# A change to a kernel

A Trainium2 kernel in raw Bass. Each change is traced through the code before it is run; then its result is given, and at the end why.

## The inputs

From the reference program:

~~~python
kernel_name = 'mk_perceiver_d2_seqx_r2_d7f2dc'
~~~

The reference program's inputs, by name, type and shape:

~~~text
x: float32 [1, 512, 512]
ctx_1024: float32 [1, 8192, 512]
mask_S2_ik0: int32 [8192]
L0_xattn_qkv_w: float32 [1536, 512]
L0_xattn_proj_w: float32 [512, 512]
L0_xattn_proj_b: float32 [512]
L0_attn_sin: float32 [2048, 32]
L0_attn_cos: float32 [2048, 32]
L0_attn_decay: float32 [16, 2, 1]
L0_attn_Wq: float32 [512, 512]
L0_attn_Wv: float32 [512, 512]
L0_attn_Wo: float32 [512, 512]
L0_attn_Wg: float32 [512, 512]
L0_attn_ln_g: float32 [512]
L0_attn_ln_b: float32 [512]
L0_ffn_w_gate: float32 [1536, 512]
L0_ffn_w_up: float32 [1536, 512]
L0_ffn_w_down: float32 [512, 1536]
L1_xattn_Wq: float32 [512, 512]
L1_xattn_Wkv: float32 [64, 512]
L1_xattn_Wc: float32 [512, 512]
L1_attn_W_in: float32 [2320, 512]
L1_attn_conv_w: float32 [1280, 4]
L1_attn_conv_b: float32 [1280]
L1_attn_dt_bias: float32 [16]
L1_attn_A_log: float32 [16]
L1_attn_D: float32 [16]
L1_attn_norm_w: float32 [1024]
L1_attn_W_out: float32 [512, 1024]
L1_ffn_w1: float32 [2048, 512]
L1_ffn_conv_w: float32 [2048, 1, 3]
L1_ffn_conv_b: float32 [2048]
L1_ffn_w2: float32 [512, 2048]
~~~

## The kernel

This version passes the check below. Parts that the changes do not touch are left out, as marked.

~~~python
from contextlib import ExitStack
import concourse.bass as bass
from concourse import mybir
F32 = mybir.dt.float32
F16 = mybir.dt.float16
BF16 = mybir.dt.bfloat16
I32 = mybir.dt.int32
U32 = mybir.dt.uint32
ALU = mybir.AluOpType
ACT = mybir.ActivationFunctionType
AX = mybir.AxisListType
RMAX = bass.bass_isa.ReduceOp.max
RADD = bass.bass_isa.ReduceOp.add
P = 128
D = 512
DT = D // P
N = 512
NT = N // P
M = 8192
MT = M // P
CH = 4
NCH = MT // CH
PAIRS = NCH // 2
# ... lines 24 to 28 left out
ATT_H = 16
DH = D // ATT_H
# ... lines 31 to 82 left out
def perceiver_kernel(nc, a, out):
    ctx = ExitStack()
    with ctx:
        def sb(name, shape, dt):
            return ctx.enter_context(nc.sbuf_tensor(name, shape, dt))
        def sem(name):
            return ctx.enter_context(nc.semaphore(name))
        X = sb("X", [P, NT, D], F32)
        XN = sb("XN", [P, NT, D], F32)
        XT = sb("XT", [P, DT, N], F32)
        IDENT = sb("IDENT", [P, P], F32)
        ONES = sb("ONES", [P, P], F32)
        MEANW = sb("MEANW", [P, P], F32)
        UPPER = sb("UPPER", [P, P], F32)
        IDENTB = sb("IDENTB", [P, P], BF16)
        FUTUREB = sb("FUTUREB", [P, P], BF16)
        ZROW = sb("ZROW", [1, D], F16)
        MASKI = sb("MASKI", [P, MT], I32)
# ... lines 101 to 107 stand in the diff
        STD = sb("STD", [P, NT], F32)
        RSTD = sb("RSTD", [P, NT], F32)
        COLS = sb("COLS", [P, 64], F32)
        SM = sb("SM", [P, 64], F32)
        arena = sb("arena", [P, 178 * 256], F32)
        PS = ctx.enter_context(nc.psum_tensor("PS", [P, 8, 512], F32))
        def view(at, shape, dt=F32):
            size = 2 if dt in (F16, BF16) else 4
            n = 1
            for s in shape:
                n *= s
            v = arena[:, at // 4:(at + n * size) // 4]
            if dt != F32:
                v = v.bitcast(dt)
            if len(shape) == 1:
                return v
            if len(shape) == 2:
                return v.rearrange("p (a b) -> p a b", a=shape[0])
            return v.rearrange("p (a b c) -> p a b c", a=shape[0], b=shape[1])
# ... lines 127 to 137 stand in the diff
        pool_marks = sem("pool_marks")
        w_in = {i: sem(f"w_in{i}") for i in (0, 1, 3, 4)}
# ... lines 140 to 156 left out
        def settle(eng):
            eng.sem_inc(settled, 1)
        def norm_tile(dve, stage, t):
            n = NT * stage + t + 1
            dve.bn_stats(STATS[:, t, :], X[:, t, :]).then_inc(ln_stats, 1)
# ... lines 162 to 164 left out
            dve.reciprocal(RSTD[:, t:t + 1], STD[:, t:t + 1]).then_inc(ln_rstd, 1)
# ... lines 166 to 168 left out
        def norm_act(act, stage):
            for t in range(NT):
                act.wait_ge(ln_var, NT * stage + t + 1)
                act.activation(STD[:, t:t + 1], MV[:, t, 1:2], ACT.Sqrt, bias=EPSC[:, 0:1]).then_inc(ln_std, 1)
        def add_tile(dve, stage, t, scale=None):
# ... lines 174 to 196 left out
        def transpose_x_act(act, stage):
            for c in range(DT):
                act.wait_ge(xt_psum, DT * stage + c + 1)
                act.copy(XT[:, c, :], PS[:, c, :]).then_inc(xt_ready, 1)
# ... lines 201 to 214 left out
        def split_x_act(act, stage):
            for c in range(DT):
                act.wait_ge(xt_psum, DT * stage + c + 1)
                act.copy(XT_HI[:, c, :], PS[:, c, :]).then_inc(xt_hi, 1)
        def split_x_dve(dve, before):
            for c in range(DT):
                dve.wait_ge(xt_hi, DT * before + c + 1)
                dve.tensor_tensor(XT_LO[:, c, :], PS[:, c, :], XT_HI[:, c, :], ALU.subtract).then_inc(xt_ready, 1)
        ST = view(0, [MT, N])
        CR = view(128 * K, [2, CH, 512])
        CHI = view(144 * K, [2, CH, 512], F16)
        CLO = view(152 * K, [2, CH, 512], F16)
        QHI = view(160 * K, [DT, N], F16)
        QLO = view(164 * K, [DT, N], F16)
        PHI = view(160 * K, [CH, N], F16)
# ... lines 230 to 236 stand in the diff
        PROJT = XN
        WVT = XT
        O = view(0, [NT, D])
        Z = view(8 * K, [DT, D])
        BIAS = view(16 * K, [D])
# ... lines 242 to 250 left out
        s0_scores = sem("s0_scores")
        s0_max = sem("s0_max")
        s0_copied = sem("s0_copied")
        s0_row = [sem("s0_row0"), sem("s0_row1")]
        s0_shift = sem("s0_shift")
        s0_exp = sem("s0_exp")
        s0_p_hi = sem("s0_p_hi")
        s0_p_lo = sem("s0_p_lo")
        s0_sum = sem("s0_sum")
# ... lines 260 to 266 stand in the diff
        ctxT = a["ctxT"]
        ctx_rows = a["ctx"].rearrange("(k j p) c -> k p j c", j=CH, p=P)
        BANKS = 8
        AHEAD_SPLIT = 2
        AHEAD_TILES = CH + 1
        AHEAD_BANK = BANKS
        def s0_sp(sp):
            for h in range(2):
# ... lines 275 to 278 left out
                if h == 0:
                    sp.dma_start(X[:, :, :], a["x"].rearrange("(t p) c -> p t c", p=P)).then_inc(x_in, 16)
            sp.dma_start(MASKI[:, :], a["mask"]).then_inc(small_in, 16)
            sp.wait_ge(pool_marks, POOL_MARK["s0_primed"])
            with sp.Fori(0, PAIRS) as i:
                for b in range(2):
                    sp.wait_ge(s0_hi, i * 2 + b + 1)
                    sp.wait_ge(s0_lo, i * 2 + b + 1)
                    sp.dma_start(CR[:, b], a["ctxT"][i * 2 + b]).then_inc(s0_chunk[b], 16)
            sp.dma_start(WVT[:, :, :], a["wvT0"].rearrange("(t p) c -> p t c", p=P)).then_inc(w_in[0], 16)
            sp.dma_start(PROJT[:, :, :], a["projT0"].rearrange("(t p) c -> p t c", p=P)).then_inc(w_in[0], 16)
            sp.wait_ge(s0_hi, NCH + AHEAD_SPLIT)
# ... lines 291 to 298 stand in the diff
            s1_loads(sp)
            s2_loads(sp)
        def setup_pool(pool, link):
            link(pool.memset(IDENT[:, :], 0.0))
            link(pool.affine_select(out=IDENT[:, :], in_=IDENT[:, :], compare_op=ALU.not_equal, fill=1.0,
# ... lines 304 to 311 left out
            link(pool.memset(MEANW[:, :], 1.0 / D))
            link(pool.memset(EPSC[:, :], EPS))
# ... lines 314 to 322 stand in the diff
            with pool.Fori(0, PAIRS) as i:
                for b in range(2):
                    c = i * 2 + b
                    pool.wait_ge(s0_chunk[b], i * 16 + 16)
                    pool.wait_ge(s0_scores, c * CH + 1)
                    settle(pool)
# ... lines 329 to 351 stand in the diff
                act.wait_ge(s0_wqk_psum, c + 1)
                act.copy(WQK[:, c, :], PS[:, 4 + c, :]).then_inc(s0_wqk, 1)
            transpose_x_act(act, 0)
# ... lines 355 to 377 stand in the diff
                if c:
                    add_round(act, c - 1)
            norm_act(act, 1)
        def s0_dve(dve, link):
# ... lines 382 to 384 left out
            dve.tensor_scalar(MASK[:, :], MASKI[:, :], 0.0, None, ALU.not_equal).then_inc(dve_marks, 1)
            for c in range(DT):
                dve.wait_ge(s0_q_hi, c + 1)
                dve.scalar_tensor_tensor(out=QLO[:, c, :], in0=PS[:, c, :], scalar=Q_SCALE, in1=QHI[:, c, :],
                                         op0=ALU.mult, op1=ALU.subtract).then_inc(s0_q_lo, 1)
            dve.memset(RUNMAX, -3.0e38).then_inc(s0_max, 1)
            with dve.Fori(0, PAIRS) as i:
                for b in range(2):
# ... lines 393 to 421 stand in the diff
                dve.tensor_scalar(O[:, t, :], PS[:, t, :], COLS[:, t:t + 1], None, ALU.mult).then_inc(s0_o, 1)
            for p in range(4):
# ... lines 424 to 430 left out
        def s0_pe(pe):
# ... lines 432 to 449 left out
            with pe.Fori(0, PAIRS) as i:
                for b in range(2):
                    c = i * 2 + b
                    pe.wait_ge(s0_hi, c + 1 + AHEAD_SPLIT)
                    pe.wait_ge(s0_lo, c + 1 + AHEAD_SPLIT)
# ... lines 455 to 460 stand in the diff
                            pe.matmul(bank, CHI[:, b, e, cols], QHI[:, e, :], start=(e == 0), stop=False)
                            pe.matmul(bank, CHI[:, b, e, cols], QLO[:, e, :], start=False, stop=False)
                            ins = pe.matmul(bank, CLO[:, b, e, cols], QHI[:, e, :], start=False,
# ... lines 464 to 477 stand in the diff
                            cols = slice(t * P, (t + 1) * P)
                            pe.matmul(PS[:, t, :], PHI[:, j, cols], CHI[:, b, j, :], start=False, stop=False)
                            pe.matmul(PS[:, t, :], PHI[:, j, cols], CLO[:, b, j, :], start=False, stop=False)
                            ins = pe.matmul(PS[:, t, :], PLO[:, j, cols], CHI[:, b, j, :], start=False, stop=False)
                        ins.then_inc(s0_pv, 1)
            for t in range(NT):
                ins = pe.matmul(PS[:, t, :], ZROW[:, 0:P], ZROW[:, :], start=False, stop=True)
            ins.then_inc(pe_marks, 1)
            pe.wait_ge(s0_sum, MT + 1)
            for t in range(NT):
                ins = pe.matmul(PS[:, 4, t:t + 1], PSUMS[:, t * P:(t + 1) * P], ONES[:, 0:1], start=True, stop=True)
            ins.then_inc(pe_marks, 1)
# ... lines 490 to 526 left out
        def s1_pool(pool, link):
            scale_pieces(pool, 0, 9)
            pool.wait_ge(s1_abs, 8)
            pool.partition_all_reduce(COLS[:, 56:64], COLS[:, 48:56], P, RADD).then_inc(pool_marks, 1)
        def s1_act(act, link):
# ... lines 532 to 535 left out
            for e in range(DT):
                for r in (2 * e, 2 * e + 1):
                    act.wait_ge(raw_in[r % 2], 16 * (r // 2 + 1))
                    act.activation(WABS[:, r % 2, :], WABS[:, r % 2, :], ACT.Abs,
                                   accum_out=COLS[:, 48 + r:49 + r]).then_inc(s1_abs, 1)
# ... lines 541 to 551 left out
            act.wait_ge(pe_marks, PE_MARK["s1_var"])
            act.activation(RSTDB, PS[:, 5, :], ACT.Sqrt, bias=EPSC[:, 0:1]).then_inc(act_marks, 1)
            norm_act(act, 2)
        def s1_dve(dve, link):
            requantise(dve, link, 4)
            dve.wait_ge(w_in[1], 7 * 16)
            for e in range(DT):
                dve.wait_ge(s1_proj, 3 * e + 1)
                dve.tensor_tensor_scan(STATE[:, e, :], LAM[:, e:e + 1].to_broadcast([P, N]), PS[:, (3 * e) % 8, :],
                                       0.0, ALU.mult, ALU.add).then_inc(s1_state, 1)
# ... lines 562 to 567 left out
            dve.wait_ge(pe_marks, PE_MARK["s1_mean"])
            for e in range(DT):
                dve.tensor_tensor(Y[:, e, :], Y[:, e, :], PS[:, 4, :], ALU.subtract).then_inc(s1_cent, 1)
            dve.wait_ge(act_marks, ACT_MARK["s1_std"])
            dve.reciprocal(RSTDB, RSTDB).then_inc(dve_marks, 1)
# ... lines 573 to 750 left out
        def s2_dve(dve, link):
# ... lines 752 to 764 left out
            dve.tensor_reduce(AM[:, 0:1], TILE_MAG[:, 0, 0:NT], AX.X, ALU.max).then_inc(s2_mag, 1)
            scale_of(0)
            link(dve.tensor_scalar(XN[:, :, :], XN[:, :, :], RC[:, 0:1], ROUND, ALU.mult, ALU.add))
            for t in range(NT):
                dve.tensor_scalar(XN[:, t, :], XN[:, t, :], ROUND, SC[:, 0:1], ALU.subtract, ALU.mult).then_inc(ln_xn, 1)
# ... lines 770 to 779 left out
            dve.tensor_reduce(AM[:, 1:2], TILE_MAG[:, 0, :], AX.X, ALU.max).then_inc(s2_mag, 1)
# ... lines 781 to 798 left out
            dve.tensor_reduce(AM[:, 2:3], TILE_MAG[:, 0, 0:SLICES], AX.X, ALU.max).then_inc(s2_mag, 1)
# ... lines 800 to 803 left out
            dve.tensor_reduce(AM[:, 3:4], TILE_MAG[:, 1, :], AX.X, ALU.max).then_inc(s2_mag, 1)
# ... lines 805 to 813 left out
            dve.tensor_reduce(AM[:, 4:5], TILE_MAG[:, 1, 0:SLICES], AX.X, ALU.max).then_inc(s2_mag, 1)
# ... lines 815 to 854 left out
        WV1 = view(96 * K, [DT, P])
        WC1 = view(98 * K, [DT, D])
        CR3 = view(106 * K, [2, CH, 512])
        CHI3 = view(122 * K, [2, CH, 512], F16)
# ... lines 859 to 866 stand in the diff
        IDX8 = view(171 * K, [2, NT, 8], U32)
        TOPV = view(172 * K, [NCH, NT])
        TOPI = view(172 * K + 512, [NCH, NT])
        FROM_END = view(173 * K, [NCH, NT], I32)
# ... lines 871 to 892 stand in the diff
        s3_tern = sem("s3_tern")
        s3_win = [sem("s3_win0"), sem("s3_win1")]
# ... lines 895 to 897 left out
        s3_piece = sem("s3_piece")
# ... lines 899 to 905 stand in the diff
        s3_scores = sem("s3_scores")
# ... lines 907 to 909 left out
        s3_memt_psum = sem("s3_memt_psum")
# ... lines 911 to 923 stand in the diff
            sp.dma_start(WQ1, a["Wq1T"].rearrange("(t p) c -> p t c", p=P)).then_inc(w_in[3], 16)
            sp.dma_start(WK1, a["Wk1T"].rearrange("(t p) c -> p t c", p=P)).then_inc(w_in[3], 16)
            sp.dma_start(WV1, a["Wv1T"].rearrange("(t p) c -> p t c", p=P)).then_inc(w_in[3], 16)
            sp.dma_start(WC1, a["Wc1T"].rearrange("(t p) c -> p t c", p=P)).then_inc(w_in[3], 16)
            sp.wait_ge(pool_marks, POOL_MARK["s3_primed"])
            sp.wait_ge(s2_up_psum, F0T)
            with sp.Fori(0, PAIRS) as i:
# ... lines 931 to 935 left out
                for b in range(2):
                    sp.wait_ge(s3_win_lo, i * 2 + b + 1)
# ... lines 938 to 952 stand in the diff
            pool.sem_inc(s3_clip, 1)
            pool.sem_inc(s3_win_lo, 2)
            pool.sem_inc(s3_scores, AHEAD_TILES)
            pool.sem_inc(s3_idx, AHEAD_BANK)
            pool.sem_inc(pool_marks, 1)
            pool.wait_ge(s2_up_psum, F0T)
            with pool.Fori(0, PAIRS) as i:
                for b in range(2):
# ... lines 961 to 963 left out
                    settle(pool)
                    pool.tensor_scalar(CHI3[:, b], CR3[:, b], 1.0, 0.0, ALU.mult, ALU.add).then_inc(s3_hi, 1)
                    pool.wait_ge(s3_hi, c + 1 + AHEAD_SPLIT)
                    pool.tensor_tensor(CLO3[:, b], CR3[:, b], CHI3[:, b], ALU.subtract).then_inc(s3_lo, 1)
                    pool.wait_ge(s3_win_hi, c + 1)
# ... lines 969 to 993 stand in the diff
                    act.wait_ge(s3_win[b], i * 16 + 16)
                    act.activation(WINRAW[b], WINRAW[b], ACT.Copy, scale=W_UP).then_inc(s3_win_up, 1)
                    act.wait_ge(s3_win_up, c + 1)
                    act.activation(WINH[:, c, :], WINRAW[b], ACT.Copy).then_inc(s3_win_hi, 1)
# ... lines 998 to 1018 stand in the diff
                dve.wait_ge(s3_q_hi, e + 1)
                dve.tensor_tensor(QLO3[:, e, :], PS[:, 4 + e, :], QHI3[:, e, :], ALU.subtract).then_inc(s3_q_lo, 1)
            with dve.Fori(0, PAIRS) as i:
                for b in range(2):
                    c = i * 2 + b
                    for t in range(NT):
                        dve.wait_ge(s3_scores, c * CH + t + 1 + AHEAD_TILES)
# ... lines 1026 to 1032 left out
                    dve.wait_ge(s3_idx, c * CH + CH + AHEAD_BANK)
                    dve.tensor_copy(TOPI[:, c, :], IDX8[:, b, :, 0])
                dve.wait_ge(s3_piece, i * 16 + 16)
                dve.tensor_scalar(TMID, TRAW, W_RECIP[:, bass.ds(i, 1)], 1.0, ALU.mult, ALU.min).then_inc(s3_clip, 1)
                dve.wait_ge(s3_clip, i + 2)
                dve.tensor_scalar(TMID, TMID, -1.0, ROUND, ALU.max, ALU.add).then_inc(s3_whole, 1)
                dve.wait_ge(s3_whole, i + 1)
                dve.tensor_scalar(W12B[:, i, :], TMID, ROUND, None, ALU.subtract).then_inc(s3_tern, 1)
            dve.wait_ge(pool_marks, POOL_MARK["s3_iota"])
            link(dve.tensor_copy(FROM_ENDF, FROM_END))
            link(dve.tensor_reduce(BEST, TOPV.rearrange("p c t -> p t c"), AX.X, ALU.max))
            link(dve.tensor_tensor(TOPI, FROM_ENDF, TOPI, ALU.subtract))
            link(dve.tensor_tensor(TOPV, TOPV, BEST.unsqueeze(1).to_broadcast([P, NCH, NT]), ALU.is_equal))
            link(dve.tensor_tensor(TOPI, TOPI, TOPV, ALU.mult))
# ... lines 1047 to 1084 stand in the diff
        def s3_pe(pe):
            pe.wait_ge(w_in[3], 64)
            for e in range(DT):
                for c in range(DT):
                    if e == 0:
                        pe.wait_ge(xt_ready, DT * 3 + c + 1)
                    ins = pe.matmul(PS[:, 4 + e, :], WQ1[:, c, e * P:(e + 1) * P], XT[:, c, :],
# ... lines 1092 to 1097 stand in the diff
                    pe.wait_ge(s3_hi, c + 1 + AHEAD_SPLIT)
                    pe.wait_ge(s3_lo, c + 1 + AHEAD_SPLIT)
                    for t in range(NT):
                        pe.wait_ge(s3_idx, c * CH + t + 1)
                        bank = PS[:, b * CH + t, :]
# ... lines 1103 to 1109 left out
            pe.wait_ge(s3_idx, MT + AHEAD_BANK)
            keep_warm(pe, 7, 6)
            pe.wait_ge(s3_mem, 16 * NT)
            for c in range(DT):
                for t in range(NT):
                    ins = pe.transpose(PS[:, c, t * P:(t + 1) * P], MEM[:, t, c * P:(c + 1) * P], IDENT[:, :])
                ins.then_inc(s3_memt_psum, 1)
            pe.wait_ge(s3_memt, DT)
            for c in range(DT):
                ins = pe.matmul(PS[:, 4, :], WK1[:, c, :], MEMT[:, c, :], start=(c == 0), stop=(c == DT - 1))
# ... lines 1120 to 1180 stand in the diff
                    ins = pe.matmul(PS[:, 4 + t, :], ATTT[:, c, t * P:(t + 1) * P], WC1[:, c, :],
                                    start=(c == 0), stop=(c == DT - 1))
# ... lines 1183 to 1217 left out
        NLA = view(SMALL + 2304, [NT, SSM_H])
# ... lines 1219 to 1254 left out
        def s4_pool(pool, link):
            pool.wait_ge(x_done, NT * 4)
            pool.memset(XBC[:, :, 0:3], 0.0).then_inc(pool_marks, 1)
            pool.wait_ge(act_marks, ACT_MARK["s4_ela"])
# ... lines 1259 to 1284 left out
        def s4_act(act, link):
# ... lines 1286 to 1305 left out
            for q in range(NT):
                if q:
                    act.wait_ge(s4_intra, q)
                for h in range(SSM_H):
                    act.wait_ge(s4_decay_psum, (SSM_H * q + h) // 4 + 1)
                    ins = act.activation(DECAY[:, h, :], PS[:, 4 + h // 4, (h % 4) * P:(h % 4 + 1) * P], ACT.Exp,
                                         bias=NLA[:, q, h:h + 1])
# ... lines 1313 to 1406 left out
        def s4_pe(pe):
# ... lines 1408 to 1424 left out
            for g in range(2 * NT):
# ... lines 1426 to 1428 left out
                rows, cols = slice(t * P, (t + 1) * P), slice(half * 512, (half + 1) * 512)
# ... lines 1430 to 1486 left out
            for t in range(NT):
                for c in range(IT):
                    rows = slice(t * P, (t + 1) * P)
# ... lines 1490 to 1504 left out
        FCB = view(1 * K, [F1T])
# ... lines 1506 to 1542 left out
        def s5_act(act, link):
# ... lines 1544 to 1548 left out
            for g in range(F1T + 2):
                if g < F1T:
                    act.wait_ge(s5_h, g + 1)
                    act.activation(CO[:, g, :], HT[:, g, 0:N], ACT.Identity, scale=FCW[:, g, 0:1],
                                   bias=FCB[:, g:g + 1]).then_inc(s5_tap0, 1)
# ... lines 1554 to 1687 left out
~~~

## The check

Each version is built for the chip and then run in the instruction-level simulator with its race detector on. The run must end, and the outputs must be finite and agree with the reference within bounds. A version can fail by a data race, a semaphore race, a deadlock, NaN or inf, wrong values, a read of memory that it has not written, or a refusal by the build. The simulator fills memory that was never written with NaN and refuses most reads of bytes that still belong to an earlier tile.

## Change 1, to the kernel above

~~~diff
--- before.py
+++ after.py
@@ -101,7 +101,6 @@
         MASK = sb("MASK", [P, MT], F32)
         W_RECIP = sb("W_RECIP", [P, 8], F32)
         W_MEAN = sb("W_MEAN", [P, 2], F32)
-        MASKC = sb("MASKC", [P, 2, CH], F32)
         EPSC = sb("EPSC", [P, 1], F32)
         STATS = sb("STATS", [P, NT, 6], F32)
         MV = sb("MV", [P, NT, 2], F32)
@@ -127,11 +126,11 @@
         K = 1024
         def marks(*names):
             return {name: n + 1 for n, name in enumerate(names)}
-        PE_MARK = marks("s0_close", "s0_den", "s1_mean", "s1_var", "s4_dt_psum", "s4_sums", "s5_row_psum", "s5_mag_psum", "s5_scale_psum")
-        DVE_MARK = marks("s0_mask", "s1_rstd", "w_scale", "s3_memidx", "s4_dtb", "s4_dta", "s4_sums_read", "s4_la", "s5_xinv", "s5_row", "s5_scale",
+        PE_MARK = marks("s0_turned", "s0_spread", "s0_close", "s0_den", "s1_mean", "s1_var", "s4_dt_psum", "s4_sums", "s5_row_psum", "s5_mag_psum", "s5_scale_psum")
+        DVE_MARK = marks("s0_mask", "s0_colmax", "s1_rstd", "w_scale", "s3_memidx", "s4_dtb", "s4_dta", "s4_sums_read", "s4_la", "s5_xinv", "s5_row", "s5_scale",
                           "s5_out_scale")
-        ACT_MARK = marks("s1_std", "s3_mks_hi", "s4_softplus", "s4_ela", "s4_rms")
-        POOL_MARK = marks("s0_primed", "const_ready", "s1_wall", "s3_primed", "s3_iota", "s3_ones", "s4_pad", "s4_wout", "s5_pad")
+        ACT_MARK = marks("s1_std", "s4_softplus", "s4_ela", "s4_rms")
+        POOL_MARK = marks("s0_primed", "const_ready", "s1_wall", "s3_primed", "s3_iota", "s4_pad", "s4_wout", "s5_pad")
         pe_marks = sem("pe_marks")
         dve_marks = sem("dve_marks")
         act_marks = sem("act_marks")
@@ -230,7 +229,8 @@
         PLO = view(172 * K, [CH, N], F16)
         PSUMS = view(164 * K, [N])
         RUNMAX = view(168 * K, [N])
-        COLMAX = view(170 * K, [N])
+        COLMAX = COLS[:, 4:4 + NT]
+        SPREAD = PS[:, 6, :]
         WQ = view(0, [DT, D])
         WK = view(8 * K, [DT, D])
         WQK = view(16 * K, [DT, D])
@@ -260,7 +260,6 @@
         s0_c_hi = sem("s0_c_hi")
         s0_c_lo = sem("s0_c_lo")
         s0_pv = sem("s0_pv")
-        s0_maskc = sem("s0_maskc")
         s0_o = sem("s0_o")
         s0_z_psum = sem("s0_z_psum")
         s0_z = sem("s0_z")
@@ -291,8 +290,8 @@
             sp.wait_ge(s0_lo, NCH + AHEAD_SPLIT)
             with sp.Fori(0, PAIRS) as i:
                 for b in range(2):
-                    sp.wait_ge(s0_c_hi, (i * 2 + b) * CH + 1)
-                    sp.wait_ge(s0_c_lo, (i * 2 + b) * CH + 1)
+                    sp.wait_ge(s0_c_hi, i * 2 + b + 1)
+                    sp.wait_ge(s0_c_lo, i * 2 + b + 1)
                     sp.dma_start(CR[:, b], ctx_rows[i * 2 + b]).then_inc(s0_row[b], 16)
             sp.wait_ge(pe_marks, PE_MARK["s0_close"])
             sp.dma_start(BIAS, a["projb0"].partition_broadcast(P)).then_inc(small_in, 16)
@@ -314,9 +313,12 @@
             link(pool.memset(ZROW[:, :], 0.0))
             pool.sem_inc(s0_hi, AHEAD_SPLIT)
             pool.sem_inc(s0_lo, AHEAD_SPLIT)
-            for s in (s0_scores, s0_c_hi, s0_c_lo, s0_pv):
+            for s in (s0_c_hi, s0_c_lo):
+                pool.sem_inc(s, AHEAD_SPLIT)
+            for s in (s0_scores, s0_pv):
                 pool.sem_inc(s, AHEAD_TILES)
-            pool.sem_inc(s0_copied, AHEAD_BANK)
+            for s in (s0_copied, s0_max):
+                pool.sem_inc(s, AHEAD_BANK)
             pool.sem_inc(pool_marks, 1)
             pool.sem_inc(pool_marks, 1)
         def s0_pool(pool, link):
@@ -329,23 +331,12 @@
                     pool.tensor_scalar(CHI[:, b], CR[:, b], 1.0, 0.0, ALU.mult, ALU.add).then_inc(s0_hi, 1)
                     pool.wait_ge(s0_hi, c + 1 + AHEAD_SPLIT)
                     pool.tensor_tensor(CLO[:, b], CR[:, b], CHI[:, b], ALU.subtract).then_inc(s0_lo, 1)
-            pool.wait_ge(s0_max, MT + 1)
-            link(pool.partition_all_reduce(COLMAX, RUNMAX, P, RMAX))
-            pool.wait_ge(s0_copied, MT + AHEAD_BANK)
-            pool.wait_ge(dve_marks, DVE_MARK["s0_mask"])
             with pool.Fori(0, PAIRS) as i:
                 for b in range(2):
                     c = i * 2 + b
-                    for j in range(CH):
-                        pool.tensor_tensor(ST[:, c * CH + j, :], ST[:, c * CH + j, :], COLMAX,
-                                           ALU.subtract).then_inc(s0_shift, 1)
-                        if j == 0:
-                            pool.wait_ge(s0_row[b], i * 16 + 16)
-                            pool.wait_ge(s0_maskc, c + 1)
-                            pool.wait_ge(s0_pv, c * CH + 1)
-                            settle(pool)
-                        pool.tensor_scalar(CHI[:, b, j, :], CR[:, b, j, :], MASKC[:, b, j:j + 1], 0.0,
-                                           ALU.mult, ALU.add).then_inc(s0_c_hi, 1)
+                    pool.wait_ge(s0_c_hi, c + 1 + AHEAD_SPLIT)
+                    settle(pool)
+                    pool.tensor_tensor(CLO[:, b], CR[:, b], CHI[:, b], ALU.subtract).then_inc(s0_c_lo, 1)
         def s0_act(act, link):
             norm_act(act, 0)
             for c in range(DT):
@@ -355,23 +346,40 @@
             for c in range(DT):
                 act.wait_ge(s0_q_psum, c + 1)
                 act.activation(QHI[:, c, :], PS[:, c, :], ACT.Copy, scale=Q_SCALE).then_inc(s0_q_hi, 1)
-            with act.Fori(0, PAIRS) as i:
+            def s0_take(c, b):
+                for j in range(CH):
+                    k = c * CH + j
+                    act.wait_ge(s0_scores, k + 1 + AHEAD_TILES)
+                    act.activation(ST[:, k, :], PS[:, b * CH + j, :], ACT.Copy).then_inc(s0_copied, 1)
+            def s0_row_hi(c, b, landed):
+                act.wait_ge(s0_row[b], landed)
+                act.wait_ge(s0_pv, (c - 1) * CH + AHEAD_TILES)
+                act.activation(CHI[:, b], CR[:, b], ACT.Copy).then_inc(s0_c_hi, 1)
+            def s0_weights(c):
+                for j in range(CH):
+                    k = c * CH + j
+                    act.wait_ge(s0_shift, k + 1)
+                    act.activation(ST[:, k, :], ST[:, k, :], ACT.Exp).then_inc(s0_exp, 1)
+                    act.wait_ge(s0_exp, k + 1)
+                    act.wait_ge(s0_pv, k + 2)
+                    settle(act)
+                    act.activation(PHI[:, j, :], ST[:, k, :], ACT.Copy, scale=MASK[:, bass.ds(k, 1)]).then_inc(s0_p_hi, 1)
+            with act.Fori(0, PAIRS - 1) as i:
                 for b in range(2):
-                    for j in range(CH):
-                        k = (i * 2 + b) * CH + j
-                        act.wait_ge(s0_scores, k + 1 + AHEAD_TILES)
-                        act.activation(ST[:, k, :], PS[:, b * CH + j, :], ACT.Copy).then_inc(s0_copied, 1)
-            with act.Fori(0, PAIRS) as i:
+                    s0_take(i * 2 + b, b)
+            s0_take(NCH - 2, 0)
+            act.wait_ge(s0_row[0], 16)
+            act.activation(CHI[:, 0], CR[:, 0], ACT.Copy).then_inc(s0_c_hi, 1)
+            s0_take(NCH - 1, 1)
+            act.wait_ge(s0_row[1], 16)
+            act.activation(CHI[:, 1], CR[:, 1], ACT.Copy).then_inc(s0_c_hi, 1)
+            act.wait_ge(dve_marks, DVE_MARK["s0_mask"])
+            with act.Fori(0, PAIRS - 1) as i:
                 for b in range(2):
-                    c = i * 2 + b
-                    for j in range(CH):
-                        k = c * CH + j
-                        act.wait_ge(s0_shift, k + 1)
-                        act.activation(ST[:, k, :], ST[:, k, :], ACT.Exp).then_inc(s0_exp, 1)
-                        act.wait_ge(s0_exp, k + 1)
-                        act.wait_ge(s0_pv, k + 2)
-                        settle(act)
-                        act.copy(PHI[:, j, :], ST[:, k, :]).then_inc(s0_p_hi, 1)
+                    s0_weights(i * 2 + b)
+                    s0_row_hi(i * 2 + b + 2, b, i * 16 + 32)
+            s0_weights(NCH - 2)
+            s0_weights(NCH - 1)
             for c in range(DT):
                 act.wait_ge(s0_z_psum, c + 1)
                 act.copy(Z[:, c, :], PS[:, c, :]).then_inc(s0_z, 1)
@@ -393,29 +401,35 @@
                     for j in range(CH):
                         k = (i * 2 + b) * CH + j
                         dve.wait_ge(s0_copied, k + 1 + AHEAD_BANK)
-                        dve.wait_ge(s0_max, k + 1)
-                        dve.tensor_tensor(RUNMAX, ST[:, k, :], RUNMAX, ALU.max).then_inc(s0_max, 1)
-            dve.wait_ge(dve_marks, DVE_MARK["s0_mask"])
+                        dve.wait_ge(s0_max, k + 1 + AHEAD_BANK)
+                        settle(dve)
+                        dve.tensor_tensor(RUNMAX, PS[:, b * CH + j, :], RUNMAX, ALU.max).then_inc(s0_max, 1)
+            dve.wait_ge(pe_marks, PE_MARK["s0_turned"])
+            dve.tensor_reduce(COLMAX, PS[:, 5, :].rearrange("p (t c) -> p t c", t=NT), AX.X,
+                              ALU.max).then_inc(dve_marks, 1)
             dve.memset(PSUMS, 0.0).then_inc(s0_sum, 1)
-            with dve.Fori(0, PAIRS) as i:
+            dve.wait_ge(pe_marks, PE_MARK["s0_spread"])
+            def s0_shift_tile(k):
+                dve.tensor_tensor(ST[:, k, :], ST[:, k, :], SPREAD, ALU.subtract).then_inc(s0_shift, 1)
+            def s0_chunk_low(c, ahead):
+                for j in range(CH):
+                    k = c * CH + j
+                    if ahead:
+                        s0_shift_tile(k + CH)
+                    dve.wait_ge(s0_p_hi, k + 1)
+                    dve.wait_ge(s0_pv, k + 2)
+                    settle(dve)
+                    dve.scalar_tensor_tensor(out=PLO[:, j, :], in0=ST[:, k, :], scalar=MASK[:, bass.ds(k, 1)],
+                                             in1=PHI[:, j, :], op0=ALU.mult, op1=ALU.subtract).then_inc(s0_p_lo, 1)
+                    dve.wait_ge(s0_sum, k + 1)
+                    dve.tensor_tensor(PSUMS, PSUMS, ST[:, k, :], ALU.add).then_inc(s0_sum, 1)
+            for j in range(CH):
+                s0_shift_tile(j)
+            with dve.Fori(0, PAIRS - 1) as i:
                 for b in range(2):
-                    c = i * 2 + b
-                    dve.wait_ge(s0_c_lo, c * CH + 1)
-                    dve.tensor_copy(MASKC[:, b, :], MASK[:, bass.ds(c * CH, CH)]).then_inc(s0_maskc, 1)
-                    dve.wait_ge(s0_maskc, c + 1)
-                    dve.wait_ge(s0_pv, c * CH + 1)
-                    for j in range(CH):
-                        k = c * CH + j
-                        dve.wait_ge(s0_c_hi, k + 1 + AHEAD_TILES)
-                        dve.scalar_tensor_tensor(out=CLO[:, b, j, :], in0=CR[:, b, j, :],
-                                                 scalar=MASKC[:, b, j:j + 1], in1=CHI[:, b, j, :],
-                                                 op0=ALU.mult, op1=ALU.subtract).then_inc(s0_c_lo, 1)
-                        dve.wait_ge(s0_p_hi, k + 1)
-                        dve.wait_ge(s0_pv, k + 2)
-                        dve.tensor_tensor(PLO[:, j, :], ST[:, k, :], PHI[:, j, :],
-                                          ALU.subtract).then_inc(s0_p_lo, 1)
-                        dve.wait_ge(s0_sum, k + 1)
-                        dve.tensor_tensor(PSUMS, PSUMS, ST[:, k, :], ALU.add).then_inc(s0_sum, 1)
+                    s0_chunk_low(i * 2 + b, True)
+            s0_chunk_low(NCH - 2, True)
+            s0_chunk_low(NCH - 1, False)
             dve.wait_ge(pe_marks, PE_MARK["s0_den"])
             link(dve.reciprocal(COLS[:, 0:NT], PS[:, 4, 0:NT]))
             for t in range(NT):
@@ -455,6 +469,7 @@
                     for j in range(CH):
                         k = c * CH + j
                         pe.wait_ge(s0_copied, k + 1)
+                        pe.wait_ge(s0_max, k + 2)
                         bank = PS[:, b * CH + j, :]
                         cols = slice(j * P, (j + 1) * P)
                         for e in range(DT):
@@ -464,14 +479,24 @@
                                             stop=(e == DT - 1))
                         ins.then_inc(s0_scores, 1)
             pe.wait_ge(s0_copied, MT + AHEAD_BANK)
+            pe.wait_ge(s0_max, MT + 1 + AHEAD_BANK)
+            for t in range(NT):
+                ins = pe.transpose(PS[:, 5, t * P:(t + 1) * P], RUNMAX[:, t * P:(t + 1) * P], IDENT[:, :])
+            ins.then_inc(pe_marks, 1)
             for t in range(NT):
                 pe.matmul(PS[:, t, :], ZROW[:, 0:P], ZROW[:, :], start=True, stop=False)
+            pe.wait_ge(dve_marks, DVE_MARK["s0_colmax"])
+            for t in range(NT):
+                ins = pe.matmul(SPREAD[:, t * P:(t + 1) * P], COLMAX[:, t:t + 1].to_broadcast([P, P]), IDENT[:, :],
+                                start=True, stop=True)
+            ins.then_inc(pe_marks, 1)
             with pe.Fori(0, PAIRS) as i:
                 for b in range(2):
                     for j in range(CH):
                         k = (i * 2 + b) * CH + j
-                        pe.wait_ge(s0_c_hi, k + 1 + AHEAD_TILES)
-                        pe.wait_ge(s0_c_lo, k + 1 + AHEAD_TILES)
+                        if j == 0:
+                            pe.wait_ge(s0_c_hi, i * 2 + b + 1 + AHEAD_SPLIT)
+                            pe.wait_ge(s0_c_lo, i * 2 + b + 1 + AHEAD_SPLIT)
                         pe.wait_ge(s0_p_hi, k + 1)
                         pe.wait_ge(s0_p_lo, k + 1)
                         for t in range(NT):
@@ -859,8 +884,7 @@
         CLO3 = view(130 * K, [2, CH, 512], F16)
         QHI3 = view(138 * K, [DT, N], F16)
         QLO3 = view(142 * K, [DT, N], F16)
-        QST = view(37 * K, [ATT_H, N], F16)
-        SHIFT = view(146 * K, [DT, 2, N], F16)
+        QS = view(146 * K, [DT, N])
         TRAW = view(154 * K, [2048])
         TMID = view(162 * K, [2048])
         TOP8 = view(170 * K, [2, NT, 8])
@@ -871,22 +895,19 @@
         FROM_ENDF = view(173 * K + 512, [NCH, NT])
         BEST = view(174 * K, [NT])
         MEMIDX = view(174 * K + 64, [NT], U32)
-        NMAX = view(174 * K + 512, [DT, NT, 4])
-        MEM = view(154 * K, [NT, D])
-        MEMT = view(162 * K, [DT, N])
-        MKS = view(170 * K, [N], F16)
-        MVAL = view(171 * K, [NT, DH])
-        PT = view(106 * K, [16, N])
+        NMAX = view(174 * K + 512, [NT * ATT_H])
+        RS3 = view(175 * K, [NT * ATT_H])
+        MEM = view(106 * K, [NT, D])
+        MEMT = view(114 * K, [DT, N])
+        MKT = view(122 * K, [N])
+        MVAL = view(124 * K, [NT, DH])
+        PB = view(126 * K, [6, N])
         ATTT = view(138 * K, [DT, N])
-        DEN = view(154 * K, [N])
+        PTB = view(154 * K, [2, NT, N])
         WINH = view(0, [4 * DT, QP], F16)
         WINL = view(18 * K + 512, [4 * DT, QP], F16)
         WINRAW = [XN[:, 2 * b:2 * b + 2, :].rearrange("p a b -> p (a b)")[:, 0:QP] for b in range(2)]
         UNITS = NT * ATT_H
-        GROUPS = DT
-        PAIRS_G = 2 * NT
-        ENTRIES = GROUPS * (PAIRS_G + 1)
-        MSHIFT = 64.0
         LAG = 4
         s3_clip = sem("s3_clip")
         s3_whole = sem("s3_whole")
@@ -899,7 +920,7 @@
         s3_q_psum = sem("s3_q_psum")
         s3_q_hi = sem("s3_q_hi")
         s3_q_lo = sem("s3_q_lo")
-        s3_qst = sem("s3_qst")
+        s3_qs = sem("s3_qs")
         s3_chunk = [sem("s3_chunk0"), sem("s3_chunk1")]
         s3_hi = sem("s3_hi")
         s3_lo = sem("s3_lo")
@@ -911,13 +932,14 @@
         s3_memt = sem("s3_memt")
         s3_kv_psum = sem("s3_kv_psum")
         s3_kv = sem("s3_kv")
-        s3_entry = sem("s3_entry")
-        s3_taken = [sem("s3_taken_even"), sem("s3_taken_odd")]
-        s3_row_hi = sem("s3_row_hi")
         s3_logits = sem("s3_logits")
+        s3_nmax = sem("s3_nmax")
         s3_p = sem("s3_p")
+        s3_pt_psum = sem("s3_pt_psum")
+        s3_pt = [sem("s3_pt_even"), sem("s3_pt_odd")]
         s3_pv = sem("s3_pv")
-        s3_den = sem("s3_den")
+        s3_rs = sem("s3_rs")
+        s3_pn = sem("s3_pn")
         s3_attt = sem("s3_attt")
         def s3_sp(sp):
             sp.wait_ge(s2_w, PIECES)
@@ -938,15 +960,7 @@
                     sp.dma_start(WINRAW[b], a["WinT"][i * 2 + b]).then_inc(s3_win[b], 16)
                 sp.wait_ge(s3_clip, i + 1)
                 sp.dma_start(TRAW, a["w12"][i]).then_inc(s3_piece, 16)
-            for g in range(GROUPS):
-                e = shift_entry(g)
-                sp.wait_ge(s3_taken[e % 2], e // 2 + 1)
-                for r in range(2):
-                    sp.dma_start(QST[96 + r:97 + r, 4 * g:4 * g + 4, :], SHIFT[0:4, g, r, :]).then_inc(s3_qst, 16)
-            sp.wait_ge(s3_logits, UNITS)
             s4_loads(sp)
-        def shift_entry(g):
-            return g * (PAIRS_G + 1) + PAIRS_G
         def s3_pool(pool, link):
             pool.sem_inc(s3_hi, AHEAD_SPLIT)
             pool.sem_inc(s3_lo, AHEAD_SPLIT)
@@ -969,25 +983,22 @@
                     pool.tensor_tensor(WINL[:, c, :], WINRAW[b], WINH[:, c, :], ALU.subtract).then_inc(s3_win_lo, 1)
             pool.wait_ge(x_done, NT * 3)
             pool.iota(FROM_END, pattern=[[-CH * P, NCH], [0, NT]], base=M, channel_multiplier=0).then_inc(pool_marks, 1)
-            pool.wait_ge(s3_tern, 8)
-            pool.wait_ge(pool_marks, POOL_MARK["s3_iota"])
-            pool.memset(MKS[96:98, :], MSHIFT).then_inc(pool_marks, 1)
             pool.wait_ge(dve_marks, DVE_MARK["s3_memidx"])
             for t in range(NT):
                 pool.indirect_dma_start(out=MEM[:, t, :], out_offset=None, in_=a["ctx"],
                                         in_offset=bass.IndirectOffsetOnAxis(ap=MEMIDX[:, t:t + 1], axis=0)
                                         ).then_inc(s3_mem, 16)
+            for u in range(UNITS):
+                pool.wait_ge(s3_rs, u + 1)
+                pool.tensor_scalar(PB[:, u % 6, :], PB[:, u % 6, :], RS3[:, u:u + 1], 1.0,
+                                   ALU.mult, ALU.mult).then_inc(s3_pn, 1)
         def s3_act(act, link):
             transpose_x_act(act, 3)
             for e in range(DT):
                 act.wait_ge(s3_q_psum, e + 1)
                 act.copy(QHI3[:, e, :], PS[:, 4 + e, :]).then_inc(s3_q_hi, 1)
-            act.wait_ge(s3_q_hi, DT)
-            act.wait_ge(s3_q_lo, DT)
-            stacked = QST.rearrange("p (g j) n -> p j g n", j=4)
-            for r, part in enumerate((QHI3, QLO3, QHI3)):
-                for j in range(4):
-                    act.dma_start(stacked[r * DH:(r + 1) * DH, j], part[j * DH:(j + 1) * DH, :, :]).then_inc(s3_qst, 16)
+                act.wait_ge(s3_q_lo, e + 1)
+                act.activation(QS[:, e, :], PS[:, 4 + e, :], ACT.Copy, scale=float(DH) ** -0.5).then_inc(s3_qs, 1)
             with act.Fori(0, PAIRS) as i:
                 for b in range(2):
                     c = i * 2 + b
@@ -998,21 +1009,28 @@
             for c in range(DT):
                 act.wait_ge(s3_memt_psum, c + 1)
                 act.copy(MEMT[:, c, :], PS[:, c, :]).then_inc(s3_memt, 1)
-            act.wait_ge(s3_kv_psum, 1)
-            act.activation(MKS[0:96, :], PS[0:96, 4, :], ACT.Copy, scale=float(DH) ** -0.5).then_inc(act_marks, 1)
-            def shift_hi(g):
-                e = shift_entry(g)
-                act.wait_ge(s3_entry, e + 1)
-                act.activation(SHIFT[0:4, g, 0, :], PS[0:4, 2 * (e % 2), :], ACT.Copy,
-                               scale=1.0 / MSHIFT).then_inc(s3_row_hi, 1)
-            shift_hi(0)
-            for n in range(UNITS):
-                act.wait_ge(s3_logits, n + 1)
-                if n >= 16:
-                    act.wait_ge(s3_pv, n // 4 - 3)
-                act.activation(PT[:, n % 16, :], PS[:, 4 + n % 2, :], ACT.Exp).then_inc(s3_p, 1)
-                if n % 16 == 10 and n // 16 < GROUPS - 1:
-                    shift_hi(n // 16 + 1)
+            def turn(u):
+                h, t = u // NT, u % NT
+                act.wait_ge(s3_pt_psum, u + 1)
+                if h >= 2:
+                    act.wait_ge(s3_pv, h - 1)
+                act.copy(PTB[:, h % 2, :, t * P:(t + 1) * P],
+                         PS[:, 4 + u % 2, :].rearrange("p (m l) -> p m l", m=NT)).then_inc(s3_pt[1], 1)
+            for u in range(UNITS + LAG):
+                if u < UNITS:
+                    act.wait_ge(s3_nmax, u + 1)
+                    if u >= 6:
+                        act.wait_ge(s3_pt_psum, u - 5)
+                    act.activation(PB[:, u % 6, :], PS[:, u % 4, :], ACT.Exp, bias=NMAX[:, u:u + 1],
+                                   accum_out=RS3[:, u:u + 1]).then_inc(s3_p, 1)
+                if u >= LAG and (u - LAG) % 2:
+                    turn(u - LAG)
+                if u >= LAG + 3 and (u - LAG - 3) % 16 == 15:
+                    g = (u - LAG - 3) // 16
+                    act.wait_ge(s3_pv, 4 * (g + 1))
+                    act.copy(ATTT[:, g, :], PS[:, 6 + g % 2, :]).then_inc(s3_attt, 1)
+            act.wait_ge(s3_pv, ATT_H)
+            act.copy(ATTT[:, DT - 1, :], PS[:, 6 + (DT - 1) % 2, :]).then_inc(s3_attt, 1)
             norm_act(act, 4)
         def s3_dve(dve, link):
             for e in range(DT):
@@ -1047,38 +1065,25 @@
             link(dve.tensor_reduce(BEST, TOPI.rearrange("p c t -> p t c"), AX.X, ALU.max))
             dve.tensor_scalar(MEMIDX, BEST, -1.0, float(M), ALU.mult, ALU.add).then_inc(dve_marks, 1)
             dve.wait_ge(s3_kv_psum, 2)
-            dve.wait_ge(act_marks, ACT_MARK["s3_mks_hi"])
-            dve.scalar_tensor_tensor(out=MKS[64:96, :], in0=PS[64:96, 4, :], scalar=float(DH) ** -0.5,
-                                     in1=MKS[64:96, :], op0=ALU.mult, op1=ALU.subtract).then_inc(s3_kv, 1)
-            dve.tensor_copy(MVAL, PS[:, 5, 0:NT * DH].rearrange("p (a b) -> p a b", a=NT)).then_inc(s3_kv, 1)
-            def take_max(e):
-                g, i = e // (PAIRS_G + 1), e % (PAIRS_G + 1)
-                dve.wait_ge(s3_entry, e + 1)
-                bank = 2 * (e % 2)
-                dve.tensor_reduce(NMAX[:, g, i // 2, 2 * (i % 2):2 * (i % 2) + 2], PS[:, bank:bank + 2, :], AX.X, ALU.max,
-                                  negate=True).then_inc(s3_taken[e % 2], 1)
-            def shift_lo(g):
-                e = shift_entry(g)
-                dve.wait_ge(s3_row_hi, g + 1)
-                dve.scalar_tensor_tensor(out=SHIFT[0:4, g, 1, :], in0=PS[0:4, 2 * (e % 2), :], scalar=1.0 / MSHIFT,
-                                         in1=SHIFT[0:4, g, 0, :], op0=ALU.mult, op1=ALU.subtract
-                                         ).then_inc(s3_taken[e % 2], 1)
-            def weighted(g):
-                dve.wait_ge(s3_pv, 4 * g + 4)
-                dve.reciprocal(DEN, PS[:, 7, :]).then_inc(s3_den, 1)
-                dve.wait_ge(s3_den, g + 1)
-                dve.tensor_tensor(ATTT[:, g, :], PS[:, 6, :], DEN, ALU.mult).then_inc(s3_attt, 1)
-            for e in range(ENTRIES):
-                g, i = e // (PAIRS_G + 1), e % (PAIRS_G + 1)
-                if i < PAIRS_G:
-                    take_max(e)
-                    if g and i == 0:
-                        shift_lo(g - 1)
-                    if g >= 2 and i == 5:
-                        weighted(g - 2)
-            shift_lo(GROUPS - 1)
-            for g in range(GROUPS - 2, GROUPS):
-                weighted(g)
+            dve.tensor_copy(MKT, PS[:, 4, :]).then_inc(s3_kv, 1)
+            dve.tensor_copy(MVAL, PS[:, 5, :].rearrange("p (a b) -> p a b", a=NT)[:, :, 0:DH]).then_inc(s3_kv, 1)
+            def turn(u):
+                h, t = u // NT, u % NT
+                dve.wait_ge(s3_pt_psum, u + 1)
+                if h >= 2:
+                    dve.wait_ge(s3_pv, h - 1)
+                dve.tensor_copy(PTB[:, h % 2, :, t * P:(t + 1) * P],
+                                PS[:, 4 + u % 2, :].rearrange("p (m l) -> p m l", m=NT)).then_inc(s3_pt[0], 1)
+            for u in range(UNITS + LAG):
+                if u < UNITS:
+                    dve.wait_ge(s3_logits, u + 1)
+                    dve.tensor_reduce(NMAX[:, u:u + 1], PS[:, u % 4, :], AX.X, ALU.max,
+                                      negate=True).then_inc(s3_nmax, 1)
+                if 1 <= u <= UNITS:
+                    dve.wait_ge(s3_p, u)
+                    dve.reciprocal(RS3[:, u - 1:u], RS3[:, u - 1:u]).then_inc(s3_rs, 1)
+                if u >= LAG and (u - LAG) % 2 == 0:
+                    turn(u - LAG)
             for t in range(NT):
                 add_tile(dve, 3, t)
                 norm_tile(dve, 4, t).then_inc(ln_xn, 1)
@@ -1092,6 +1097,7 @@
                                     start=(c == 0), stop=(c == DT - 1))
                 ins.then_inc(s3_q_psum, 1)
             pe.wait_ge(s3_q_lo, DT)
+            pe.wait_ge(s3_qs, DT)
             with pe.Fori(0, PAIRS) as i:
                 for b in range(2):
                     c = i * 2 + b
@@ -1120,61 +1126,41 @@
             ins.then_inc(s3_kv_psum, 1)
             for t in range(NT):
                 for c in range(DT):
-                    ins = pe.matmul(PS[:, 5, t * DH:(t + 1) * DH], MEMT[:, c, t * P:(t + 1) * P], WV1[:, c, 0:DH],
+                    ins = pe.matmul(PS[:, 5, t * P:(t + 1) * P], MEMT[:, c, t * P:(t + 1) * P], WV1[:, c, :],
                                     start=(c == 0), stop=(c == DT - 1))
             ins.then_inc(s3_kv_psum, 1)
             pe.wait_ge(s3_kv, 2)
-            pe.wait_ge(s3_qst, 12 * 16)
-            pe.wait_ge(pool_marks, POOL_MARK["s3_ones"])
-            def entry(e):
-                g, i = e // (PAIRS_G + 1), e % (PAIRS_G + 1)
-                bank = 2 * (e % 2)
-                if e >= 2:
-                    pe.wait_ge(s3_taken[e % 2], e // 2)
-                if i < PAIRS_G:
-                    t, pair = i // 2, i % 2
-                    for k in range(2):
-                        h = 4 * g + 2 * pair + k
-                        ins = pe.matmul(PS[:, bank + k, :], QST[0:96, h, t * P:(t + 1) * P], MKS[0:96, :],
-                                        start=True, stop=True)
-                else:
-                    pe.wait_ge(s3_taken[(e - 1) % 2], (e - 1) // 2 + 1)
-                    for t in range(NT):
-                        ins = pe.matmul(PS[0:4, bank, t * P:(t + 1) * P], NMAX[:, g, t, :], IDENT[:, :],
-                                        start=True, stop=True)
-                ins.then_inc(s3_entry, 1)
-            def shifted(n):
-                g, m, j = n // 16, (n // 4) % 4, n % 4
-                if n % 16 == 0:
-                    pe.wait_ge(s3_qst, 12 * 16 + 32 * (g + 1))
-                if n >= 2:
-                    pe.wait_ge(s3_p, n - 1)
-                pe.matmul(PS[:, 4 + n % 2, :], MKS[0:98, m * P:(m + 1) * P], QST[0:98, 4 * g + j, :],
+            def logits(u):
+                h, t = u // NT, u % NT
+                rows = slice(DH * (h % 4), DH * (h % 4) + DH)
+                if u >= 4:
+                    pe.wait_ge(s3_p, u - 3)
+                pe.matmul(PS[:, u % 4, :], QS[rows, h // 4, t * P:(t + 1) * P], MKT[rows, :],
                           start=True, stop=True).then_inc(s3_logits, 1)
-            def weigh(b):
-                g, m = b // 4, b % 4
-                pe.wait_ge(s3_p, 4 * b + 4)
-                if m == 0 and g:
-                    pe.wait_ge(s3_attt, g)
-                for bank in (6, 7):
-                    for j in range(4):
-                        left = MVAL[:, m, :] if bank == 6 else ONES[:, 0:DH]
-                        ins = pe.matmul(PS[DH * j:DH * (j + 1), bank, :], left, PT[:, (4 * b + j) % 16, :],
-                                        start=(m == 0), stop=(m == NT - 1))
+            def turn(u):
+                pe.wait_ge(s3_pn, u + 1)
+                if u >= 2:
+                    pe.wait_ge(s3_pt[u % 2], u // 2)
+                for m in range(NT):
+                    ins = pe.transpose(PS[:, 4 + u % 2, m * P:(m + 1) * P], PB[:, u % 6, m * P:(m + 1) * P],
+                                       IDENT[:, :])
+                ins.then_inc(s3_pt_psum, 1)
+            def weigh(h):
+                pe.wait_ge(s3_pt[0], 2 * h + 2)
+                pe.wait_ge(s3_pt[1], 2 * h + 2)
+                if h >= 8:
+                    pe.wait_ge(s3_attt, h // 4 - 1)
+                for m in range(NT):
+                    ins = pe.matmul(PS[DH * (h % 4):DH * (h % 4) + DH, 6 + (h // 4) % 2, :], MVAL[:, m, :],
+                                    PTB[:, h % 2, m, :], start=(m == 0), stop=(m == NT - 1))
                 ins.then_inc(s3_pv, 1)
-            first = PAIRS_G + 1 + 4
-            steps = (0, 2, 4, 6, 9, 10, 12, 14, 15)
-            for e in range(first):
-                entry(e)
-            for n in range(UNITS + LAG):
-                if n < UNITS:
-                    shifted(n)
-                    if n % 16 in steps:
-                        e = first + 9 * (n // 16) + steps.index(n % 16)
-                        if e < ENTRIES:
-                            entry(e)
-                if n >= LAG and (n - LAG) % 4 == 3:
-                    weigh((n - LAG) // 4)
+            for u in range(UNITS + LAG + 2):
+                if u < UNITS:
+                    logits(u)
+                if LAG <= u < UNITS + LAG:
+                    turn(u - LAG)
+                if u >= LAG + 2 and (u - LAG - 2) % NT == NT - 1:
+                    weigh((u - LAG - 2) // NT)
             pe.wait_ge(s3_attt, DT)
             for t in range(NT):
                 for c in range(DT):
~~~

### Trace

1. The hunks in order.
 - Constants: MASKC goes. PE marks gain s0_turned and s0_spread, DVE gains s0_colmax, ACT loses s3_mks_hi, POOL loses s3_ones.
 - COLMAX moves to COLS[:, 4:8], and SPREAD is PSUM bank 6. s0_maskc goes.
 - SP: row loads wait per chunk.
 - Priming: s0_c_hi and s0_c_lo by 2, s0_max by 8.
 - Pool: the partition reduce, the shift and the masked CHI go; CLO for rows stays on Pool.
 - ACT: takes scores, makes row CHI, and applies the mask in PHI.
 - DVE: max from PSUM, COLMAX, shift, and masked PLO.
 - PE: transposes into bank 5, spread into bank 6, per-chunk waits.
 - Stage 3: views QS, MEM, MEMT, MKT, PB, PTB, RS3; new semaphores; SP loses the QST copies and `sp.wait_ge(s3_logits, UNITS)`; Pool, ACT, DVE and PE run per-unit softmax.

2. Mark counts. PE now increments after the transposes (1), the spread (2), the close (3) and the denominators (4), which is the list order. DVE: mask 1, colmax 2. The increments of both removed marks (the MKS activation and the MSHIFT memset) are gone too, so later marks still match their increments.

3. Score banks. PE waits `s0_copied >= k+1` and `s0_max >= k+2`. With priming 8 and the memset 1, tile 8 needs s0_max 10, hence one max done, which is tile 0. Tile 63 needs 65, hence tiles 0..55. DVE waits for copied k+9, so ACT has finished with the bank before DVE reads it; there is no ACT/DVE collision. Can other increments satisfy a wait? For k=0 the threshold 2 cannot be met by the memset alone, and DVE's loop needs 9, which is priming plus memset. It closes.

4. Maximum. PE waits s0_max at 73 = 8+1+64, then transposes RUNMAX to bank 5. DVE reduces "p (t c)" over c, giving COLMAX[q,t]. The matmul with lhsT = COLMAX column broadcast and rhs = IDENT gives out[m,n] = COLMAX[n], the same on every partition. The wait on dve_marks 2 sits before it. Bank 6 is then only read until the last shift. Zeroing banks 0..3 comes after all copies and maxima. It closes.

5. DVE lost `wait_ge(dve_marks, s0_mask)`. Can MASK be read stale? DVE waits for s0_spread, which PE raises after dve_marks 2, so the mask write is complete. ACT waits for s0_mask itself.

6. Row chunks. SP loads chunk 0 after c_hi>=1 (priming) and s0_lo 18, so CR is free. ACT writes CHI[:, 0] after take of chunk 14, whose last wait shows tile 59's scores done; PE is through with that half. Chunk 15 is the same for half 1. Chunk 2: landed 32, and s0_pv >= 1*4+5 = 9, that is four tiles of chunk 0. Last loop trip, i=6, b=1: chunk 15, landed 128, pv >= 61, tiles 0..55, so chunk 13 is done. Pool makes CLO after c_hi >= c+3, and PE waits for both.
 A cycle? ACT's row step for c+2 waits on PV of c, which needs PLO from DVE; DVE's shift of k+4 has no wait of its own on ACT and stands behind the s0_p_hi and s0_pv waits of tiles before k: ACT raises the former before that row step, and the latter need PV of earlier chunks. CHI and CLO of chunk c+1 were already launched. No cycle.

7. PHI/PLO. k=4 waits s0_pv 6, one real completion, tile 0: slot 0 is free. Mask moves from the context rows to the weights; PSUMS still sums unmasked exp, as before. `ST[k+CH]` in the last chunk is not touched because ahead is False; chunk 14 reaches row 63. The numbers agree.

8. Legality. DVE's shift has one PSUM input. ACT's Copy with `scale=MASK[:, bass.ds(k, 1)]` is a [P,1] pointer, which the Trainium skill lists for ACTIVATE's scale; it does not say whether Copy restricts it or whether a register offset there is refused. DVE already uses such an offset on W_RECIP. A residual build risk remains.

9. Stage 3 bytes in K: MEM 106-114, MEMT 114-122, MKT 122-124, MVAL 124-124.5, PB 126-138, ATTT 138-146, QS 146-154, PTB 154-170, NMAX 174.5-174.75, RS3 175-175.25. None overlap while live. MEM lies on CR3: the gather waits for s3_memidx, which follows every score, which follows every s3_lo. PTB lies on TRAW/TMID: DVE's last use precedes memidx on DVE, and ACT's first PTB write follows the gather. So Pool's removed s3_tern wait protected only the old MEM place.

10. QS. ACT reads bank 4+e after s3_q_lo e+1, so DVE is out of the bank; PE waits s3_qs 4 before scores overwrite banks 4..7. Bank reads are ordered.

11. Units. logits(u) uses bank u%4 after s3_p >= u-3, that is unit u-4 read by ACT, itself after DVE's maximum. K=32 operands start at partitions 0/32/64/96, allowed row tiles. Same-bank reuse from a different row tile is held by s3_p. MKT rows 96:128 need Wk1T repeated four times; the old code took rows 0:96 as high, high and low of one key, implying repetition, but the input lines are left out.

12. PB slot u%6: exp(6) waits s3_pt_psum 1, unit 0 transposed. Chain exp, reciprocal, Pool scale, transpose: s3_p, s3_rs, s3_pn all at u+1. turn(2) waits s3_pt[0] >= 1; turn(3) waits s3_pt[1] >= 1. PTB half h%2 waits s3_pv >= h-1, so head h-2 is consumed. weigh(0) waits 2 and 2.

13. Cycle test by program steps. PE step u needs ACT exp(u-4); turn(u-4) needs DVE step u-3, which needs logits(u-3). ACT step 22 waits s3_pv 4, raised at PE step 21. weigh(8), at PE step 41, waits s3_attt 1, raised at ACT step 22; weigh(12), at 57, needs 2, raised at 38. The last weigh, u=69, gives s3_pv 16, and ACT's final copy makes s3_attt 4. All steps point backwards.

14. Accumulation: each head's quadrant begins with start at m=0 in bank 6+(h//4)%2; the other quadrants' bits are not touched. MVAL reads the first 32 of each 128-column block, matching the widened matmul. The final projections use banks 4..7 after attt 4.

15. The removed s3_logits wait before `s4_loads(sp)`. QST at 37-53K, whose reads it covered, no longer exists. Could the loads also strike weights or QS now that they start earlier? The body of s4_loads and its own waits are left out, so this stays open.

16. Every printed ordering closes. The riskiest new access is row CHI over score CHI, closed by s0_take's `act.wait_ge(s0_scores, k + 1 + AHEAD_TILES)` at tiles 59 and 63. What remains is the unseen s4_loads (a race), the ACT scale pointer (a refusal) and the layout of Wk1T from step 11, none shown by a printed line. The forecast is a pass.

Verdict before the run: it passes the check (chance of passing: 80 in 100).

### Result

The version passed the check. It also gave the right result on a Trainium2 chip.

## Why change 1 passed

A near version failed with a data race:

~~~text
PsumBankConflict: PSUM bank conflict (core 0): DVE READ(PS) and the earlier Activation READ(PS) both use PSUM bank 0, partitions 0-31, and nothing orders them: the earlier instruction is Activation instruction #17 and engine DVE is only synchronized with Activation instructions through #16.
Prior Instruction I-821 : ACT Activation out=[dt.float32@arena_set:R[Activation_tmp_819][[45568, 128], [1, 512]]] in=[dt.float32@PS_set:[[4096, 128], [1, 512]], 0, 1, 0] func=ActivationFunctionType.Copy  update:S[s0_copied]++1
[cut]
~~~

From that version to this one:

~~~diff
--- before.py
+++ after.py
@@ -401,5 +401,5 @@
                     for j in range(CH):
                         k = (i * 2 + b) * CH + j
-                        dve.wait_ge(s0_scores, k + 1 + AHEAD_TILES)
+                        dve.wait_ge(s0_copied, k + 1 + AHEAD_BANK)
                         dve.wait_ge(s0_max, k + 1 + AHEAD_BANK)
                         settle(dve)
~~~

The change moves the running maximum from the SBUF copy to the scores in PSUM: `dve.tensor_tensor(RUNMAX, PS[:, b * CH + j, :], RUNMAX, ALU.max)`. ACT still copies that same bank to `ST[:, k, :]`, so one bank now has two readers on different engines. The Trainium skill's PSUM page counts reads against reads as a bank collision when two engines touch one bank and quadrant at once.

The line that keeps it right is `dve.wait_ge(s0_copied, k + 1 + AHEAD_BANK)`. `s0_copied` is raised by ACT's copy and primed by 8, so k + 9 means that the copy of tile k has completed.

The near version waited on `s0_scores` there. ACT's copy waits on the same semaphore at the same value, so both readers were released together. The message names an Activation Copy that updates `s0_copied` against a DVE read in bank 0, partitions 0-31, with DVE synchronized only through Activation #16 while #17 is the copy. The DVE instruction is not printed; it is likely this max.

The bank also needs both readers finished before PE refills it. `pe.wait_ge(s0_copied, k + 1)` and the new `pe.wait_ge(s0_max, k + 2)` ensure that: tile 8 needs 10 = 8 priming + 1 memset + 1 max.

The trace in hindsight. The forecast was right. Step 3 decided it: it saw that "DVE waits for copied k+9, so ACT has finished with the bank before DVE reads it", which is the order the near version lacked. Step 16 ranked another access, row `CHI`, as the riskiest.

Two steps are false. Step 1 says that `CLO` for rows "stays on Pool", but the old code made it on DVE, in the removed `dve.scalar_tensor_tensor(out=CLO[:, b, j, :], ...)`; the change moves it to Pool, and step 6 orders it there correctly. Step 9 says the removed `s3_tern` wait "protected only the old MEM place". It also stood before `pool.memset(MKS[96:98, :], MSHIFT)`, and the old `MKS` at 170 K lay on `TOP8`. That memset is gone, so the removal stays sound.

Step 8's doubt about the `bass.ds` scale pointer is settled by the build. Steps 11 and 15 rested on left-out lines (the layout of `Wk1T`, the body of `s4_loads`). The correct values and the absence of a reported race settle both for this version.

To carry over. When a read moves from an SBUF copy to the PSUM bank and quadrant that another engine is copying from, order it against that copy: let one of the two wait on the other's completion, not both on the producer's semaphore alone, and make the bank's next writer wait until both readers have finished.
